# A change to a kernel

A Trainium2 kernel in raw Bass. Each change is traced through the code before it is run; then its result is given, and at the end why.

## The inputs

From the reference program:

~~~python
kernel_name = 'mk_lm_tower_d1_tok_ids768_r4_01feb7'
~~~

The reference program's inputs, by name, type and shape:

~~~text
x: int32 [8, 1024]
L0_tok_weight: float32 [50257, 192]
L0_attn_Wq: float32 [192, 192]
L0_attn_Wk: float32 [192, 192]
L0_attn_Wv: float32 [192, 192]
L0_attn_Wo: float32 [192, 192]
L0_ffn_W1_w: float32 [192, 576]
L0_ffn_W1_b: float32 [576]
L0_ffn_W2_w: float32 [192, 192]
L0_ffn_W2_b: float32 [192]
L0_ffn_r_w: float32 [192, 8]
L0_ffn_r_b: float32 [8]
L0_ffn_fc_w: float32 [8, 192, 768]
L0_ffn_fc_b: float32 [8, 768]
L0_ffn_proj_w: float32 [8, 768, 192]
L0_ffn_proj_b: float32 [8, 192]
L0_ffn_ln1_w: float32 [192]
L0_ffn_ln1_b: float32 [192]
L0_ffn_ln2_w: float32 [192]
L0_ffn_ln2_b: float32 [192]
~~~

## The kernel

This version passes the check below. Parts that the changes do not touch are left out, as marked.

~~~python
import concourse.bass as bass
from concourse import mybir
from contextlib import ExitStack
B, N, D = 8, 1024, 192
HEADS, DH = 12, 16
P = 128
GROUP = 4
G = HEADS // GROUP
TT = N // P
HALF = 512
NH = N // HALF
KD = 96
KT = D // KD
# ... lines 14 to 22 left out
LOWEST = -3.0e38
LN_EPS, GLOBAL_EPS = 1e-5, 1e-12
SCORE_SCALE, CHANNEL_SCALE = DH ** -0.5, N ** -0.5
# ... lines 26 to 32 stand in the diff
def key_tiles(half):
    return range(4 * (half + 1))
def diagonal(half, kt):
    return kt // 4 == half
def first_column(half, kt):
    return max(0, P * kt - HALF * half)
def max_tiles(half):
    return [(t, h, c) for t in range(4 * half, 4 * half + 4) for h in range(GROUP) for c in range(t // 4 + 1)]
class Order:
    BANKED = {"QK": "prep", "V": "prep", "XT": "prep", "SHIFT": "side", "SUMS": "side", "NORM": "side", "OUT": "side"}
    def __init__(self):
        self.jobs, self.count = [], {}
    def add(self, kind, **what):
        self.jobs.append((kind, what | {"before": dict(self.count)}))
        self.tally(kind)
        if kind in self.BANKED:
            self.tally(self.BANKED[kind])
    def tally(self, kind):
        self.count[kind] = self.count.get(kind, 0) + 1
def max_jobs(o, g, half, ahead):
    for t, h, c in max_tiles(half):
        yield lambda t=t, h=h, c=c: o.add("MAX", g=g, t=t, h=h, c=c, ahead=ahead)
    yield lambda: o.add("NEGATE", g=g, half=half)
def step(o, g, maxi, prep, next_ln, outs):
    for half in range(NH):
# ... lines 58 to 79 left out
        kts = list(key_tiles(half))
        maxima = list(max_jobs(o, maxi, half, 1)) if maxi is not None else []
        every, slots = len(maxima), GROUP * len(kts)
        for i in range(len(kts) + 1):
            if i < len(kts):
                for h in range(GROUP):
                    o.add("SCORE", g=g, half=half, kt=kts[i], h=h)
                    while every - len(maxima) < (GROUP * i + h + 1) * every // slots:
                        maxima.pop(0)()
                    while side and side[0][0] == GROUP * i + h:
# ... lines 90 to 95 stand in the diff
                    o.tally("DIAGONAL")
        assert not side
        o.add("EVAC", g=g, half=half)
    o.tally("UNIT")
def tail_order():
    o = Order()
    o.add("SUMS", g=G - 1, half=1)
    o.add("NORM", g=G - 1, half=1)
# ... lines 104 to 132 left out
    for half in range(NH):
# ... lines 134 to 137 left out
def batch_order(first, last):
    o = Order()
    units = list(range(G)) + [None if last else g for g in range(G - 1)]
    for g in range(G):
        step(o, units[g], units[g + 1], units[g + 2], g == 0 and not last, g == 0 and not first)
# ... lines 143 to 174 stand in the diff
    for order, times in parts:
        out.append((times if times > 1 else None, first, order, dict(start)))
        first += times
        for kind, n in order.count.items():
            start[kind] = start.get(kind, 0) + n * times
    return out
class Numbers:
    def __init__(self, start, per, loop, eng=None):
        self.start, self.per, self.loop, self.eng, self.held = start, per, loop, eng, {}
    def __call__(self, kind, what, each=1, more=0):
        fixed = each * (self.start.get(kind, 0) + what["before"].get(kind, 0)) + more
        per = each * self.per.get(kind, 0)
        if not per or isinstance(self.loop, int):
            return fixed
# ... lines 189 to 204 stand in the diff
    nc.disable_value_cache = True
    HEAD = head_order()
# ... lines 207 to 214 stand in the diff
            return whole.enter_context(nc.sbuf_tensor(name, shape, dt))
        hid = keep("hid", [P, B * TT, D], f32)
        ident = keep("ident", [P, P], f32)
        minus_half = keep("minus_half", [P, TT], f32)
        stat = keep("stat", [P, TT, nc.vector.BN_STATS_DIM], f32)
        mean_var = keep("mean_var", [P, TT, 2], f32)
# ... lines 221 to 226 stand in the diff
                        work(order, Numbers(start, order.count, b, eng), b + first if first else b)
                else:
                    work(order, Numbers(start, {}, 0), first)
        def wait(eng, sem, value):
            if not isinstance(value, int) or value > 0:
                eng.wait_ge(sem, value)
        attn = ExitStack()
        with attn:
            def sb(name, shape, dt):
                return attn.enter_context(nc.sbuf_tensor(name, shape, dt))
            def pb(name, shape, dt=f32):
                return attn.enter_context(nc.psum_tensor(name, shape, dt))
            def sem(name):
                return attn.enter_context(nc.semaphore(name))
            ids = sb("ids", [P, B * TT], i32)
# ... lines 242 to 244 left out
            xT = sb("xT", [KD, KT, N], f32)
# ... lines 246 to 268 left out
            ids_in = sem("ids_in")
            weights_in = sem("weights_in")
            gathered = [sem(f"gathered{b}") for b in range(B)]
            landed = sem("landed")
            const_pool = sem("const_pool")
            const_dve = sem("const_dve")
            stats_done = sem("stats_done")
            rstd_done = sem("rstd_done")
# ... lines 277 to 298 left out
            passed = {eng: sem(f"passed_{name}") for name, eng in
                      (("vector", nc.vector), ("gpsimd", nc.gpsimd))}
            def run(eng, work):
                run_stretches(eng, work, HEAD, STRETCHES)
            def apart(eng):
                eng.sem_inc(passed[eng], 1)
# ... lines 305 to 307 left out
            def _(sp):
                sp.dma_start(ids[:, :], tok).then_inc(ids_in, 16)
                for dst, src in ((wqk_sb, wqk), (wv_sb, wv), (wo_sb, wo)):
                    sp.dma_start(dst[:], src).then_inc(weights_in, 16)
                sp.wait_ge(const_dve, 4)
                def work(order, before, b):
                    for kind, w in order.jobs:
                        if kind == "STACK":
                            sp.wait_ge(part3_done, before("QK", w))
                            for s in range(SLOTS):
                                for dst, which, row in ((qs, Q_PARTS[s], 0), (ks, K_PARTS[s], P // 2)):
                                    sp.dma_start(dst[DH * s:DH * (s + 1), w["g"], :, :],
                                                 part[which][row:row + P // 2, :]).then_inc(stacked, 16)
                        if kind == "SHIFT":
                            sp.wait_ge(side_drained, before("side", w, 1, 2))
                            for r in range(SHIFT):
                                sp.dma_start(qs[STACK + r:STACK + r + 1, w["g"], :, half_of(w)],
                                             shift_row[GROUP * r:GROUP * (r + 1), :]).then_inc(shifted, 16)
# ... lines 326 to 331 stand in the diff
                pool.memset(mask[:, :], 0.0).then_inc(const_pool, 1)
                pool.memset(minus_half[:, :], -0.5).then_inc(const_pool, 1)
# ... lines 334 to 336 left out
                                       pattern=[[-1, P]], channel_multiplier=1).then_inc(const_pool, 1)
                pool.affine_select(out=pick[:, :], in_=pick[:, :], compare_op=ALU.not_equal, fill=1.0, base=-DH,
# ... lines 339 to 355 stand in the diff
                            pool.wait_ge(stats_done, before("LN", w, 2 * TT, 2 * TT))
                            apart(pool)
                            pool.tensor_scalar(rstd[:, :], mean_var[:, :, 1], LN_EPS, None, ALU.add).then_inc(rstd_done, 1)
                            pool.wait_ge(rstd_done, before("LN", w, 2, 1))
                            pool.tensor_tensor(rstd[:, :], rstd[:, :], minus_half[:, :], ALU.pow).then_inc(rstd_done, 1)
                        if kind == "QK":
                            c = half_of(w)
                            pool.wait_ge(prep_drained, before("prep", w, 1, 2))
                            apart(pool)
                            pool.tensor_copy(part[1][:, c], rest[:, w["half"], :]).then_inc(part2_done, 1)
                            pool.wait_ge(part2_done, before("QK", w, 1, 1))
                            pool.tensor_tensor(part[2][:, c], rest[:, w["half"], :], part[1][:, c], ALU.subtract).then_inc(part3_done, 1)
                        if kind == "SUMS":
                            pool.wait_ge(side_drained, before("side", w, 1, 2))
                            apart(pool)
# ... lines 371 to 373 left out
                        if kind == "SCORE" and diagonal(w["half"], w["kt"]) and w["h"] == GROUP - 1:
                            pool.wait_ge(exp_done, before("SCORE", w, 1, 3))
                            c = first_column(w["half"], w["kt"])
                            tile = prob[:, w["before"].get("BLOCK", 0) % PROBS, :, c:c + P]
# ... lines 378 to 384 stand in the diff
                act.sem_inc(o_evacuated, 1)
                act.wait_ge(weights_in, 16 * 3)
                act.wait_ge(const_dve, 4)
                def work(order, before, b):
                    for kind, w in late(order.jobs, ("XT", "QK", "SHIFT", "EVAC"), 2):
                        if kind == "XT":
                            act.wait_ge(prep_filled, before("prep", w, 1, 1))
                            act.activation(xT[:, w["k"], half_of(w)], prep_ps[0:KD, :], ACT.Copy).then_inc(prep_drained, 1)
                        if kind == "QK":
                            wait(act, stacked, before("STACK", w, STACK_DMAS))
                            act.wait_ge(prep_filled, before("prep", w, 1, 1))
                            act.activation(part[0][:, half_of(w)], prep_ps[:, :], ACT.Copy).then_inc(part1_done, 1)
                        if kind == "SHIFT":
                            wait(act, shifted, before("SHIFT", w, SHIFT_DMAS))
                            act.wait_ge(side_filled, before("side", w, 1, 1))
                            act.activation(shift_row[:, :], side_ps16[0:SHIFT * GROUP, 0:HALF], ACT.Copy).then_inc(side_drained, 1)
                        if kind == "SCORE":
                            c = first_column(w["half"], w["kt"])
                            if w["h"] == 0:
                                act.wait_ge(value_done, before("BLOCK", w, 1, 1))
                            act.wait_ge(score_filled, before("SCORE", w, 1, 1))
                            act.activation(prob[:, w["before"].get("BLOCK", 0) % PROBS, w["h"], c:HALF],
                                           score_ps[:, w["before"].get("SCORE", 0) % 2, c:HALF],
                                           ACT.Exp, scale=SCORE_SCALE).then_inc(exp_done, 1)
                        if kind == "EVAC":
                            act.wait_ge(side_drained, before("side", w, 1, 1))
                            act.wait_ge(value_done, before("VALUE", w, 1, PROBS))
                            act.activation(on[:, w["g"], half_of(w)], o_ps[:, :], ACT.Copy).then_inc(o_evacuated, 1)
                run(act, work)
            @block.vector
            def _(dve):
                dve.memset(v[:, :, :, :, DH:VW], 1.0).then_inc(const_dve, 1)
                dve.memset(ks[STACK:STACK + SHIFT, :, :, :], 1.0).then_inc(const_dve, 1)
                dve.memset(o_ps[:, :], 0.0).then_inc(const_dve, 1)
                dve.memset(maxima[:, :, :, :], LOWEST).then_inc(const_dve, 1)
                dve.sem_inc(max_drained, MAX_BANKS)
                dve.sem_inc(side_drained, 1)
                dve.sem_inc(prep_drained, 1)
                dve.wait_ge(const_dve, 4)
                dve.wait_ge(const_pool, 9)
                dve.wait_ge(weights_in, 16 * 3)
                def row(x, i):
                    return x[:, bass.ds(i, 1), :].rearrange("p a d -> p (a d)")
                def work(order, before, b):
                    for kind, w in late(order.jobs, ("QK", "V", "SUMS", "NORM", "OUT"), 2):
                        if kind == "LN":
                            nb = 0 if order is HEAD else b + 1
                            dve.wait_ge(landed, nb + 1)
                            for t in range(TT):
                                dve.bn_stats(stat[:, t, :], row(hid, TT * nb + t)).then_inc(stats_done, 1)
                            dve.wait_ge(stats_done, before("LN", w, 2 * TT, TT))
                            apart(dve)
                            for t in range(TT):
                                dve.bn_aggr(mean_var[:, t, :], stat[:, t, :]).then_inc(stats_done, 1)
                            dve.wait_ge(rstd_done, before("LN", w, 2, 2))
# ... lines 440 to 445 left out
                            dve.tensor_tensor(rest[:, w["half"], :], prep_ps[:, :], part[0][:, half_of(w)],
                                              ALU.subtract).then_inc(prep_drained, 1)
# ... lines 448 to 481 left out
                        if kind == "OUT":
                            dve.wait_ge(side_filled, before("side", w, 1, 1))
                            rows = hid[:, bass.ds(TT * (b - w["late"]) + 2 * w["pair"], 2), :]
# ... lines 485 to 488 left out
            def _(pe):
                pe.sem_inc(value_done, PROBS)
                pe.wait_ge(const_pool, 9)
                pe.wait_ge(const_dve, 4)
# ... lines 493 to 495 left out
                def work(order, before, b):
                    for kind, w in order.jobs:
                        if kind in ("XT", "QK", "V"):
                            if kind == "XT" and w["k"] == 0 and w["half"] == 0:
                                pe.wait_ge(ln_done, before("LN", w, TT))
# ... lines 501 to 576 left out
        nrm = keep("nrm", [P, B * TT, D], f32)
        row_stats = keep("row_stats", [P, B * TT, nc.vector.BN_STATS_DIM], f32)
        channel = ExitStack()
        with channel:
            def sb(name, shape, dt=f32):
                return channel.enter_context(nc.sbuf_tensor(name, shape, dt))
            def pb(name, shape):
                return channel.enter_context(nc.psum_tensor(name, shape, f32))
            def sem(name):
                return channel.enter_context(nc.semaphore(name))
# ... lines 587 to 595 stand in the diff
            s_masked = sb("s_masked", [KD, KT, KD])
            s_top = sb("s_top", [KD, KT])
            s_low = sb("s_low", [KD, KT, KD])
            s_exp = sb("s_exp", [KD, KT, KD])
            s_sum = sb("s_sum", [KD, KT])
# ... lines 601 to 608 stand in the diff
            rows_ps = pb("rows_ps", [P, 2, HALF])
            out_ps = pb("out_ps", [P, 2, HALF])
            weights_in = sem("weights2_in")
            const_pool = sem("const2_pool")
            const_dve = sem("const2_dve")
            stats_done = sem("stats2a_done")
            rstd_done = sem("rstd2_done")
            ln_done = sem("ln2_done")
            kept = sem("kept")
            turned = sem("turned")
            turned_out = sem("turned_out")
            gram_filled = sem("gram_filled")
            gram_out = sem("gram_out")
            chain_filled = sem("chain_filled")
            chain_out = sem("chain_out")
            low_done = sem("low_done")
# ... lines 625 to 631 stand in the diff
            passed = {eng: sem(f"passed2_{name}") for name, eng in (("vector", nc.vector), ("gpsimd", nc.gpsimd))}
            block = channel.enter_context(nc.Block())
            def apart(eng):
# ... lines 635 to 642 stand in the diff
                    sp.dma_start(dst[:, :, :], src).then_inc(weights_in, 16)
            @block.gpsimd
            def _(pool):
# ... lines 646 to 650 left out
                pool.wait_ge(const_pool, 2)
                pool.affine_select(out=heads, in_=heads, compare_op=ALU.is_ge, fill=NEG, base=DH - 1,
# ... lines 653 to 679 stand in the diff
                            act.activation(gram[0:TALL[w["i"]], w["i"], :], gram_ps[0:TALL[w["i"]], 0:D + 1],
                                           ACT.Copy).then_inc(gram_out, 1)
                        if kind == "SCORES":
                            act.wait_ge(low_done, before("SCORES", w, 1, 1))
# ... lines 684 to 718 stand in the diff
                            for k in range(KT):
                                ins = dve.tensor_copy(mixed[0:TALL[k], k, :], chain_ps[0:TALL[k], D * k:D * (k + 1)])
                            ins.then_inc(chain_out, 1)
                        if kind == "SCORES":
                            dve.wait_ge(chain_filled, before("SCORES", w, 4, 2))
                            s_ps = chain_ps[0:KD, 0:D].rearrange("p (m e) -> p m e", m=KT)
                            dve.tensor_tensor(s_masked[:, :, :], s_ps, blocks[:, :, :], ALU.add).then_inc(chain_out, 1)
                            dve.wait_ge(chain_out, before("SCORES", w, 4, 3))
                            dve.tensor_reduce(s_top[:, :], s_masked[:, :, :], AX.X, ALU.max).then_inc(soft, 1)
                            dve.wait_ge(soft, before("SCORES", w, 4, 1))
                            dve.tensor_tensor(s_low[:, :, :], s_masked[:, :, :], s_top[:, :].unsqueeze(2).to_broadcast([KD, KT, KD]),
                                              ALU.subtract).then_inc(low_done, 1)
                            dve.wait_ge(exp2_done, before("SCORES", w, 1, 1))
                            dve.tensor_reduce(s_sum[:, :], s_exp[:, :, :], AX.X, ALU.add).then_inc(soft, 1)
                            dve.wait_ge(soft, before("SCORES", w, 4, 2))
                            dve.reciprocal(s_inv[:, :], s_sum[:, :]).then_inc(soft, 1)
                            dve.wait_ge(soft, before("SCORES", w, 4, 3))
                            dve.tensor_tensor(attend[:, :, :], s_exp[:, :, :], s_inv[:, :].unsqueeze(2).to_broadcast([KD, KT, KD]),
                                              ALU.mult).then_inc(soft, 1)
                        if kind == "TURN":
                            dve.wait_ge(chain_filled, before("TURN", w, 4, 3))
                            dve.tensor_copy(attendT[:, :, :], chain_ps[0:KD, 0:D].rearrange("p (m c) -> p m c", m=KT)).then_inc(chain_out, 1)
# ... lines 741 to 760 stand in the diff
            def _(pe):
                pe.wait_ge(weights_in, 16 * 4)
                pe.wait_ge(const_dve, 3)
                def transpose(out, in_, one):
                    return pe.matmul(out, in_, one, is_transpose=True, start=True, stop=True)
                def tile(k):
                    return slice(KD * k, KD * k + TALL[k])
                def work(order, before, b):
                    for kind, w in order.jobs:
                        if kind == "GRAM":
                            if w["i"] == 0:
                                pe.wait_ge(ln_done, before("GRAM", w, TT // 2, TT))
                            pe.wait_ge(gram_out, before("GRAM", w, 1, 1))
# ... lines 774 to 777 left out
                        if kind == "XT":
                            pe.wait_ge(turned_out, before("XT", w, 1, 1))
# ... lines 780 to 783 left out
                        if kind == "MIX":
                            pe.wait_ge(gram_out, before("MIX", w, KT, KT + 1))
                            pe.wait_ge(chain_out, before("MIX", w, 4, 1))
# ... lines 787 to 791 left out
                        if kind == "SCORES":
                            pe.wait_ge(chain_out, before("SCORES", w, 4, 2))
# ... lines 794 to 798 left out
                        if kind == "TURN":
                            pe.wait_ge(soft, before("TURN", w, 4, 4))
                            pe.wait_ge(chain_out, before("TURN", w, 4, 3))
                            for m in range(KT):
                                ins = transpose(chain_ps[0:KD, KD * m:KD * (m + 1)], attend[:, m, :], ident[0:KD, 0:KD])
                            ins.then_inc(chain_filled, 1)
                        if kind == "UNITE":
                            pe.wait_ge(chain_out, before("UNITE", w, 4, 4))
                            for k in range(KT):
                                for m in range(KT):
                                    ins = pe.matmul(chain_ps[0:TALL[k], D * k + KD * m:D * k + KD * (m + 1)],
# ... lines 810 to 836 stand in the diff
        with moe:
            def sb(name, shape, dt=f32):
                return moe.enter_context(nc.sbuf_tensor(name, shape, dt))
            def pb(name, shape):
                return moe.enter_context(nc.psum_tensor(name, shape, f32))
            def sem(name):
                return moe.enter_context(nc.semaphore(name))
            ROWS = B * TT
# ... lines 845 to 927 left out
            def _(sp):
# ... lines 929 to 937 left out
                def load(batch, parity):
                    for c in range(TOP):
                        e = sp.value_load(which_row[0:1, bass.ds(batch.times(TOP, c), 1)], min_val=0, max_val=E - 1)
                        sp.dma_start(fc[:, parity, c, :, :], fc_w[bass.ds(e, 1), :, :].rearrange("a (k p) f -> p (a k) f", p=KD)).then_inc(weights_in[parity], 16)
# ... lines 942 to 944 left out
                def work(batch, more):
                    if more:
                        sp.wait_ge(bias_done, batch.times(1, 1))
                        sp.sem_inc(passed, 1)
                        nxt = Batch(batch.pair, 1) if batch.odd == 0 else Batch(batch.pair + 1, 0)
                        load(nxt, 1 - batch.odd)
# ... lines 951 to 957 left out
            def _(pool):
# ... lines 959 to 968 left out
                def work(batch, more):
                    pool.wait_ge(x1_done, batch.times(1, 1))
                    pool.wait_ge(bias_done, batch.times(1, 1))
                    pool.tensor_tensor(nrm[:, bass.ds(batch.times(TT), TT), :], x1[:, batch.odd, :, :],
                                       pj_bias[:, batch.odd, :].unsqueeze(1).to_broadcast([P, TT, D]), ALU.add).then_inc(x1_kept, 1)
                    pool.wait_ge(stats2_done, batch.times(TT, TT))
                    rows = nrm[:, bass.ds(batch.times(TT), TT), :]
                    pool.tensor_tensor(rows, rows, ln_b[:, 2, :].unsqueeze(1).to_broadcast([P, TT, D]), ALU.mult).then_inc(finished, 1)
                    rows = hid[:, bass.ds(batch.times(TT), TT), :]
                    pool.tensor_tensor(rows, rows, ln_b[:, 3, :].unsqueeze(1).to_broadcast([P, TT, D]), ALU.add).then_inc(finished, 1)
# ... lines 979 to 983 left out
                for b in range(B):
                    pool.wait_ge(final_1, b + 1)
                    rows = nrm[:, TT * b:TT * (b + 1), :]
                    pool.tensor_tensor(rows, rows, c_b[:, :].unsqueeze(1).to_broadcast([P, TT, D]), ALU.add).then_inc(final_2, 1)
            @block.scalar
            def _(act):
# ... lines 990 to 999 left out
                def work(batch, more):
                    act.wait_ge(weights_in[batch.odd], batch.pair * LOADS + LOADS)
                    for half in range(NH):
                        for i in range(HT):
                            act.wait_ge(fc_filled, batch.times(NH * HT, HT * half + i + 1))
                            act.activation(act_h[:, i, :], fc_ps[:, i % 4, :], ACT.Gelu_apprx_tanh,
                                           bias=fcb[:, batch.odd, i // FT, i % FT:i % FT + 1]).then_inc(gelu_done, 1)
                    if more:
                        turn(batch.times(4, 4))
                turn(0)
                by_batch(act, work)
            count = [0]
            @block.vector
            def _(dve):
# ... lines 1014 to 1053 left out
                def work(batch, more):
# ... lines 1055 to 1065 left out
                    for half in range(NH):
                        for pair in range(2):
# ... lines 1068 to 1071 left out
                            rows = nrm[:, bass.ds(batch.times(TT, 2 * i), 2), :]
# ... lines 1073 to 1091 left out
                dve.wait_ge(stats2_done, ROWS)
# ... lines 1093 to 1097 left out
                for b in range(B):
                    rows = slice(TT * b, TT * (b + 1))
# ... lines 1100 to 1102 left out
            def _(pe):
# ... lines 1104 to 1112 left out
                def averages(norm, moments_at):
                    pe.wait_ge(small, moments_at)
                    pe.matmul(xt_ps[:, norm, 0:2], average[:, :], moments[:, norm, :], start=True, stop=True).then_inc(small_pe, 1)
                    pe.wait_ge(small, moments_at + 3)
                    pe.matmul(xt_ps[:, norm, 4:5], average[:, :], spread[:, norm, 1:2], start=True, stop=True).then_inc(small_pe, 1)
# ... lines 1118 to 1128 left out
                def turn(parity, x1_at, first):
                    pe.wait_ge(x1_done, x1_at)
                    for k in range(KT):
                        for half in range(NH):
                            pe.wait_ge(xt_drained, first + (NH * k + half + 1))
# ... lines 1134 to 1137 left out
                def work(batch, more):
                    p = batch.odd
                    pe.wait_ge(weights_in[p], batch.pair * LOADS + LOADS)
                    for half in range(NH):
                        if half == 0:
                            pe.wait_ge(xt_drained, batch.times(4, 6))
                        for i in range(HT):
                            pe.wait_ge(gelu_done, batch.times(NH * HT, HT * half + i + 1))
                            for k in range(KT):
                                ins = pe.matmul(fc_ps[:, i % 4, :], fc[:, p, i // FT, k, P * (i % FT):P * (i % FT + 1)],
                                                x1T[:, k, HALF * half:HALF * (half + 1)], start=k == 0, stop=k == KT - 1)
                            ins.then_inc(fc_filled, 1)
                        if half == NH - 1 and more:
                            turn(1 - p, batch.times(1, 2), batch.times(4, 4))
                        pe.wait_ge(scaled, batch.times(TOP, TOP))
                        pe.wait_ge(gelu_done, batch.times(NH * HT, HT * (half + 1) + 4))
                        for pair in range(2):
                            pe.wait_ge(z_drained, batch.times(4, 2 * half + pair + 1))
                            for t in range(2):
                                c = 2 * pair + t
                                for i in range(HT):
                                    ins = pe.matmul(z_ps[:, pair, D * t:D * (t + 1)], act_h[:, i, P * c:P * (c + 1)],
                                                    pj[:, p, i // FT, i % FT, :], start=i == 0, stop=i == HT - 1)
                            ins.then_inc(z_filled, 1)
# ... lines 1162 to 1166 left out
def layout(given):
    import numpy as np
    out = {}
    ids = np.asarray(given["x"])
# ... lines 1171 to 1179 left out
    for h in range(GROUP):
        out["wo"][32 * h:32 * h + DH] = o.reshape(G, GROUP, DH, D)[:, h].transpose(1, 0, 2)
    def tall(w, b):
        rows = np.zeros((KD + 1, KT, w.shape[1]), w.dtype)
        rows[:KD] = w.reshape(KT, KD, -1).transpose(1, 0, 2)
        rows[KD, 1] = b
        return rows
    w1, b1 = np.asarray(given["L0_ffn_W1_w"]), np.asarray(given["L0_ffn_W1_b"])
# ... lines 1188 to 1194 stand in the diff
    norms = [np.asarray(given["L0_ffn_" + n]) for n in ("ln1_w", "ln1_b", "ln2_w", "ln2_b")]
    out["ln"] = np.stack(norms)
    out["ln_cols"] = np.ascontiguousarray(np.stack(norms[:2]).reshape(2, KT, KD).transpose(2, 0, 1))
    return out
def kernel(**inputs):
    import numpy as np
# ... lines 1201 to 1205 left out
    for name in INPUTS:
        a = np.ascontiguousarray(laid[name])
        arrays[f"in_{name}"] = a
        args.append(nc.dram_tensor(f"in_{name}", a.shape, mybir.dt.from_np(a.dtype), kind="ExternalInput").ap())
    args.append(nc.dram_tensor("out_rows", (B, N, D), mybir.dt.float32, kind="ExternalOutput").ap())
# ... lines 1211 to 1213 left out
~~~

## The check

Each version is built for the chip and then run in the instruction-level simulator with its race detector on. The run must end, and the outputs must be finite and agree with the reference within bounds. A version can fail by a data race, a semaphore race, a deadlock, NaN or inf, wrong values, a read of memory that it has not written, or a refusal by the build. The simulator fills memory that was never written with NaN and refuses most reads of bytes that still belong to an earlier tile.

## Change 1, to the kernel above

~~~diff
--- before.py
+++ after.py
@@ -26,7 +26,7 @@
 Q_PARTS = (0, 0, 1, 1, 0, 2)
 K_PARTS = (0, 1, 0, 1, 2, 0)
 TALL = (KD, KD + 1)
-RUN = KD
+THIRD = D // 3
 MOMENTS, VARIANCE = 1, 6
 YSUM, XMEAN, NEGTOP, CHOSEN, GATES = 13, 15, 17, 21, 22
 MOMENTS_2, VARIANCE_2, ADDEND = 23, 28, 31
@@ -90,6 +90,8 @@
                         _, kind, what = side.pop(0)
                         o.add(kind, **what)
                 o.tally("BLOCK")
+                if diagonal(half, kts[i]):
+                    o.tally("DIAGONAL_SCORES")
             if i > 0:
                 o.add("VALUE", g=g, half=half, kt=kts[i - 1], last=i == len(kts))
                 if diagonal(half, kts[i - 1]):
@@ -143,32 +145,40 @@
     return o
 def channel_head():
     o = Order()
-    o.add("LN")
+    o.add("STAT", u=0)
+    o.add("LN", u=0)
     for i in range(KT):
         o.add("GRAM", i=i)
     for i in range(4):
-        o.add("XT", k=i // NH, half=i % NH)
-    o.add("LN")
+        o.add("XT", k=i // NH, half=i % NH, u=0)
+    o.add("STAT", u=1)
+    o.add("LN", u=1)
     return o
-def channel_order(gram, norm):
+def channel_pair(last):
     o = Order()
-    o.add("MIX")
-    if gram:
-        o.add("GRAM", i=0)
-    o.add("SCORES")
-    if gram:
-        o.add("GRAM", i=1)
-    o.add("TURN")
-    o.add("UNITE")
-    for i in range(4):
-        o.add("ROWS", a=i // 2, half=i % 2)
-    if gram:
+    for u in range(2):
+        gram, norm = not (last and u), not last
+        o.add("MIX", u=u)
+        if norm:
+            o.add("STAT", u=u + 2)
+        if gram:
+            o.add("GRAM", i=0)
+        o.add("SCORES", u=u)
+        if gram:
+            o.add("GRAM", i=1)
+            o.add("XT", k=0, half=0, u=1 - u)
+        o.add("TURN", u=u)
+        if gram:
+            o.add("XT", k=0, half=1, u=1 - u)
+        o.add("UNITE", u=u)
         for i in range(4):
-            o.add("XT", k=i // NH, half=i % NH)
-    for i in range(4):
-        o.add("OUT", pair=i)
-    if norm:
-        o.add("LN")
+            if gram and i < NH:
+                o.add("XT", k=1, half=i, u=1 - u)
+            o.add("ROWS", n=i, u=u)
+        for i in range(4):
+            o.add("OUT", pair=i, u=u)
+            if norm and i == 1:
+                o.add("LN", u=u + 2)
     return o
 def stretches(head, parts):
     out, start, first = [], dict(head.count), 0
@@ -189,16 +199,12 @@
         if per not in self.held:
             self.held[per] = self.eng.snap(self.loop * per)
         return self.held[per] + fixed
-def pieces(flat):
-    out, at = [], 0
-    while at < RUN:
-        r, token = divmod(flat + at, N)
-        count = min(RUN - at, N - token)
-        if at % 64 and count > 32:
-            count = 32
-        out.append((at, count, r, token))
-        at += count
-    return out
+def rows_of(n):
+    for i in range(2):
+        for upper in range(2):
+            for r in range(3):
+                s, third = divmod(N // 64 * r + 2 * (2 * n + i) + upper, 3)
+                yield 64 * upper, i, r, third, s
 def build(nc, tok, table, wqk, wv, wo, wk2, wq2, wvT2, w2, r_w, r_b, fc_w, fc_b, pj_w, pj_b, ln, ln_cols, out):
     f32, bf16, i32, u32 = mybir.dt.float32, mybir.dt.bfloat16, mybir.dt.int32, mybir.dt.uint32
     ALU, ACT, AX = mybir.AluOpType, mybir.ActivationFunctionType, mybir.AxisListType
@@ -207,8 +213,7 @@
     STRETCHES = stretches(HEAD, [(batch_order(True, False), 1), (batch_order(False, False), B - 2),
                                  (batch_order(False, True), 1), (tail_order(), 1)])
     HEAD_2 = channel_head()
-    STRETCHES_2 = stretches(HEAD_2, [(channel_order(True, True), B - 2), (channel_order(True, False), 1),
-                                     (channel_order(False, False), 1)])
+    STRETCHES_2 = stretches(HEAD_2, [(channel_pair(False), B // 2 - 1), (channel_pair(True), 1)])
     whole = ExitStack()
     with whole:
         def keep(name, shape, dt):
@@ -221,6 +226,8 @@
         rstd = keep("rstd", [P, TT], f32)
         def run_stretches(eng, work, head, parts):
             work(head, Numbers({}, {}, 0), 0)
+            run_batches(eng, work, parts)
+        def run_batches(eng, work, parts):
             for batches, first, order, start in parts:
                 if batches:
                     with eng.Fori(0, batches) as b:
@@ -326,6 +333,18 @@
                 run(sp, work)
             @block.gpsimd
             def _(pool):
+                def gather(tiles):
+                    for i in tiles:
+                        pool.indirect_dma_start(
+                            out=hid[:, i, :], out_offset=None, in_=table,
+                            in_offset=bass.IndirectOffsetOnAxis(ap=ids[:, i:i + 1].bitcast(u32), axis=0)
+                        ).then_inc(gathered[i // TT], 16)
+                def land(batches):
+                    for b in batches:
+                        pool.wait_ge(gathered[b], 16 * TT)
+                        pool.sem_inc(landed, 1)
+                pool.wait_ge(ids_in, 16)
+                gather(range(TT))
                 pool.memset(ident[:, :], 0.0).then_inc(const_pool, 1)
                 pool.memset(identb[:, :], 0.0).then_inc(const_pool, 1)
                 pool.memset(pick[:, :], 0.0).then_inc(const_pool, 1)
@@ -339,17 +358,6 @@
                                    pattern=[[-32, GROUP]], channel_multiplier=1).then_inc(const_pool, 1)
                 pool.affine_select(out=mask[:, HALF - P:HALF], in_=mask[:, HALF - P:HALF], compare_op=ALU.is_ge,
                                    fill=NEG, base=0, pattern=[[-1, P]], channel_multiplier=1).then_inc(const_pool, 1)
-                pool.wait_ge(ids_in, 16)
-                for b in range(B):
-                    for t in range(TT):
-                        i = TT * b + t
-                        pool.indirect_dma_start(
-                            out=hid[:, i, :], out_offset=None, in_=table,
-                            in_offset=bass.IndirectOffsetOnAxis(ap=ids[:, i:i + 1].bitcast(u32), axis=0)
-                        ).then_inc(gathered[b], 16)
-                for b in range(B):
-                    pool.wait_ge(gathered[b], 16 * TT)
-                    pool.sem_inc(landed, 1)
                 def work(order, before, b):
                     for kind, w in order.jobs:
                         if kind == "LN":
@@ -378,7 +386,17 @@
                             apart(pool)
                             pool.affine_select(out=tile, in_=tile, compare_op=ALU.is_ge, fill=0.0, base=0,
                                                pattern=[[0, GROUP], [1, P]], channel_multiplier=-1).then_inc(masked, 1)
-                run(pool, work)
+                            if order is STRETCHES[0][2]:
+                                each = (B - 2) * TT // (G * TT)
+                                at = 2 * TT + each * w["before"].get("DIAGONAL_SCORES", 0)
+                                gather(range(at, at + each))
+                    if order is STRETCHES[0][2]:
+                        land(range(2, B))
+                land([0])
+                work(HEAD, Numbers({}, {}, 0), 0)
+                gather(range(TT, 2 * TT))
+                land([1])
+                run_batches(pool, work, STRETCHES)
             @block.scalar
             def _(act):
                 act.sem_inc(exp_done, 2)
@@ -587,9 +605,9 @@
             wq_sb = sb("wq2_sb", [KD + 1, KT, D])
             wk_sb = sb("wk2_sb", [KD + 1, KT, D])
             wvT_sb = sb("wvT2_sb", [KD, KT, D + 1])
-            w2_sb = sb("w2_sb", [KD + 1, KT, D])
+            w2_sb = sb("w2_sb", [P, 2, D])
             x = sb("x_rows", [P, TT, D + 1])
-            xT = sb("xT2", [KD + 1, KT, N])
+            xT = sb("xT2", [KD + 1, 2, KT, N])
             gram = sb("gram", [KD + 1, KT, D + 1])
             mixed = sb("mixed", [KD + 1, KT, D])
             blocks = sb("blocks", [KD, KT, KD])
@@ -601,8 +619,8 @@
             s_inv = sb("s_inv", [KD, KT])
             attend = sb("attend", [KD, KT, KD])
             attendT = sb("attendT", [KD, KT, KD])
-            united = sb("united", [KD + 1, KT, 3, 64])
-            rowsT = sb("rowsT", [KD + 1, KT, 64, 16])
+            united = sb("united", [KD + 1, KT, D])
+            rowsT = sb("rowsT", [P, 2, 64, 16])
             xt_ps = pb("xt2_ps", [P, 2, HALF])
             gram_ps = pb("gram_ps", [P, HALF])
             chain_ps = pb("chain_ps", [P, HALF])
@@ -625,7 +643,8 @@
             exp2_done = sem("exp2_done")
             soft = sem("soft")
             rows_filled = sem("rows_filled")
-            rows_out = sem("rows_out")
+            rows_out_act = sem("rows_out_act")
+            rows_out_dve = sem("rows_out_dve")
             out_filled = sem("out_filled")
             out_out = sem("out_out")
             out_stats = sem("out_stats")
@@ -635,8 +654,13 @@
                 eng.sem_inc(passed[eng], 1)
             def run(eng, work):
                 run_stretches(eng, work, HEAD_2, STRETCHES_2)
-            def norm_batch(order, before, b, w):
-                return (1 if w["before"].get("LN", 0) else 0) if order is HEAD_2 else b + 2
+            def tiles(b, w, t=0):
+                return b * (2 * TT) + (TT * w["u"] + t)
+            def outputs_of(w, first, i, r):
+                return rows_ps[first:first + THIRD, w["n"] % 2, D * i:D * (i + 1)].rearrange("p (q r) -> p r q", r=3)[:, r, :]
+            def third_of(third):
+                first = THIRD * (third % 2)
+                return rowsT[first:first + THIRD, third // 2, :, :]
             @block.sync
             def _(sp):
                 for dst, src in ((wq_sb, wq2), (wk_sb, wk2), (wvT_sb, wvT2), (w2_sb, w2)):
@@ -653,27 +677,27 @@
                                    pattern=[[0, KT], [DH, KD // DH], [0, DH]], channel_multiplier=-1).then_inc(const_pool, 1)
                 def work(order, before, b):
                     for kind, w in order.jobs:
-                        if kind == "LN":
-                            pool.wait_ge(stats_done, before("LN", w, 2 * TT, 2 * TT))
+                        if kind == "STAT":
+                            pool.wait_ge(stats_done, before("STAT", w, 2 * TT, 2 * TT))
                             apart(pool)
                             pool.tensor_scalar(rstd[:, :], mean_var[:, :, 1], LN_EPS, None, ALU.add).then_inc(rstd_done, 1)
-                            pool.wait_ge(rstd_done, before("LN", w, 2, 1))
+                            pool.wait_ge(rstd_done, before("STAT", w, 2, 1))
                             pool.tensor_tensor(rstd[:, :], rstd[:, :], minus_half[:, :], ALU.pow).then_inc(rstd_done, 1)
+                        if kind == "LN":
                             pool.wait_ge(ln_done, before("LN", w, TT, TT))
                             apart(pool)
-                            pool.tensor_copy(nrm[:, bass.ds(TT * norm_batch(order, before, b, w), TT), :],
-                                             x[:, :, 0:D]).then_inc(kept, 1)
+                            pool.tensor_copy(nrm[:, bass.ds(tiles(b, w), TT), :], x[:, :, 0:D]).then_inc(kept, 1)
                 run(pool, work)
             @block.scalar
             def _(act):
                 act.sem_inc(turned_out, 2)
                 act.sem_inc(gram_out, 1)
-                act.sem_inc(rows_out, 2)
+                act.sem_inc(rows_out_act, 2)
                 def work(order, before, b):
                     for kind, w in order.jobs:
                         if kind == "XT":
                             act.wait_ge(turned, before("XT", w, 1, 1))
-                            act.activation(xT[0:KD, w["k"], HALF * w["half"]:HALF * (w["half"] + 1)],
+                            act.activation(xT[0:KD, w["u"], w["k"], HALF * w["half"]:HALF * (w["half"] + 1)],
                                            xt_ps[0:KD, w["half"], :], ACT.Copy).then_inc(turned_out, 1)
                         if kind == "GRAM":
                             act.wait_ge(gram_filled, before("GRAM", w, 1, 1))
@@ -684,35 +708,37 @@
                             act.activation(s_exp[:, :, :], s_low[:, :, :], ACT.Exp, scale=CHANNEL_SCALE).then_inc(exp2_done, 1)
                         if kind == "ROWS":
                             act.wait_ge(rows_filled, before("ROWS", w, 1, 1))
-                            act.activation(rowsT[0:KD, w["a"], :, 8 * w["half"]:8 * (w["half"] + 1)].rearrange("p q s -> p s q"),
-                                           rows_ps[0:KD, w["half"], :].rearrange("p (s q) -> p s q", q=64),
-                                           ACT.Copy).then_inc(rows_out, 1)
+                            for first, i, r, third, srow in rows_of(w["n"]):
+                                if first:
+                                    ins = act.activation(third_of(third)[:, :, srow], outputs_of(w, first, i, r), ACT.Copy)
+                            ins.then_inc(rows_out_act, 1)
                 run(act, work)
             @block.vector
             def _(dve):
                 dve.memset(x[:, :, D:D + 1], 1.0).then_inc(const_dve, 1)
-                dve.memset(xT[KD:KD + 1, :, :], 1.0).then_inc(const_dve, 1)
-                dve.memset(rowsT[KD:KD + 1, :, :, :], 1.0).then_inc(const_dve, 1)
+                dve.memset(xT[KD:KD + 1, :, :, :], 1.0).then_inc(const_dve, 1)
+                dve.memset(rowsT[THIRD:THIRD + 1, 1, :, :], 1.0).then_inc(const_dve, 1)
                 dve.sem_inc(chain_out, 1)
                 dve.sem_inc(out_out, 2)
+                dve.sem_inc(rows_out_dve, 2)
                 dve.wait_ge(const_pool, 3)
                 def row(t, i):
                     return t[:, bass.ds(i, 1), :].rearrange("p a d -> p (a d)")
                 def work(order, before, b):
                     for kind, w in order.jobs:
-                        if kind == "LN":
-                            nb = norm_batch(order, before, b, w)
+                        if kind == "STAT":
                             for t in range(TT):
-                                dve.bn_stats(stat[:, t, :], row(hid, TT * nb + t)).then_inc(stats_done, 1)
-                            dve.wait_ge(stats_done, before("LN", w, 2 * TT, TT))
+                                dve.bn_stats(stat[:, t, :], row(hid, tiles(b, w, t))).then_inc(stats_done, 1)
+                            dve.wait_ge(stats_done, before("STAT", w, 2 * TT, TT))
                             apart(dve)
                             for t in range(TT):
                                 dve.bn_aggr(mean_var[:, t, :], stat[:, t, :]).then_inc(stats_done, 1)
+                        if kind == "LN":
                             wait(dve, turned, before("XT", w))
                             wait(dve, kept, before("LN", w))
                             dve.wait_ge(rstd_done, before("LN", w, 2, 2))
                             for t in range(TT):
-                                dve.tensor_scalar(x[:, t, 0:D], row(hid, TT * nb + t), mean_var[:, t, 0:1],
+                                dve.tensor_scalar(x[:, t, 0:D], row(hid, tiles(b, w, t)), mean_var[:, t, 0:1],
                                                   rstd[:, t:t + 1], ALU.subtract, ALU.mult).then_inc(ln_done, 1)
                         if kind == "MIX":
                             dve.wait_ge(chain_filled, before("MIX", w, 4, 1))
@@ -741,20 +767,26 @@
                         if kind == "UNITE":
                             dve.wait_ge(chain_filled, before("UNITE", w, 4, 4))
                             for k in range(KT):
-                                ins = dve.tensor_copy(united[0:TALL[k], k, :, :],
-                                                      chain_ps[0:TALL[k], D * k:D * (k + 1)].rearrange("p (q r) -> p r q", r=3))
+                                ins = dve.tensor_copy(united[0:TALL[k], k, :], chain_ps[0:TALL[k], D * k:D * (k + 1)])
                             ins.then_inc(chain_out, 1)
+                        if kind == "ROWS":
+                            dve.wait_ge(rows_filled, before("ROWS", w, 1, 1))
+                            apart(dve)
+                            for first, i, r, third, srow in rows_of(w["n"]):
+                                if not first:
+                                    ins = dve.tensor_copy(third_of(third)[:, :, srow], outputs_of(w, first, i, r))
+                            ins.then_inc(rows_out_dve, 1)
                         if kind == "OUT":
                             if w["pair"] == 0:
                                 dve.wait_ge(kept, before("MIX", w))
                             dve.wait_ge(out_filled, before("OUT", w, 1, 1))
-                            rows = nrm[:, bass.ds(TT * b + 2 * w["pair"], 2), :]
+                            rows = nrm[:, bass.ds(tiles(b, w, 2 * w["pair"]), 2), :]
                             dve.tensor_tensor(rows, out_ps[:, w["pair"] % 2, 0:2 * D].rearrange("p (t d) -> p t d", d=D), rows,
                                               ALU.add).then_inc(out_out, 1)
                             dve.wait_ge(out_out, before("OUT", w, 1, 3))
                             for t in range(2):
-                                dve.bn_stats(row(row_stats, TT * b + 2 * w["pair"] + t),
-                                             row(nrm, TT * b + 2 * w["pair"] + t)).then_inc(out_stats, 1)
+                                dve.bn_stats(row(row_stats, tiles(b, w, 2 * w["pair"] + t)),
+                                             row(nrm, tiles(b, w, 2 * w["pair"] + t))).then_inc(out_stats, 1)
                 run(dve, work)
                 dve.wait_ge(out_stats, B * TT)
             @block.tensor
@@ -810,27 +842,27 @@
                                                     wvT_sb[:, m, tile(k)], attendT[:, m, :], start=True, stop=True)
                             ins.then_inc(chain_filled, 1)
                         if kind == "ROWS":
-                            if w["a"] == 0 and w["half"] == 0:
+                            if w["n"] == 0:
                                 pe.wait_ge(chain_out, before("UNITE", w, 4, 1))
-                                pe.wait_ge(turned_out, before("XT", w, 1, 2))
-                            pe.wait_ge(rows_out, before("ROWS", w, 1, 1))
-                            for s in range(8 * w["half"], 8 * (w["half"] + 1)):
-                                q0 = 64 * (s - 8 * w["half"])
-                                for first, count, r, token in pieces(D * s + RUN * w["a"]):
-                                    for k in range(KT):
-                                        ins = pe.matmul(rows_ps[first:first + count, w["half"], q0:q0 + 64],
-                                                        xT[0:TALL[k], k, token:token + count],
-                                                        united[0:TALL[k], k, r, :], start=k == 0, stop=k == KT - 1)
+                                pe.wait_ge(turned_out, before("UNITE", w, 4, 6))
+                            pe.wait_ge(rows_out_act, before("ROWS", w, 1, 1))
+                            pe.wait_ge(rows_out_dve, before("ROWS", w, 1, 1))
+                            for i in range(2):
+                                first = P * (2 * w["n"] + i)
+                                for k in range(KT):
+                                    ins = pe.matmul(rows_ps[:, w["n"] % 2, D * i:D * (i + 1)], xT[0:TALL[k], w["u"], k, first:first + P],
+                                                    united[0:TALL[k], k, :], start=k == 0, stop=k == KT - 1)
                             ins.then_inc(rows_filled, 1)
                         if kind == "OUT":
                             if w["pair"] == 0:
-                                pe.wait_ge(rows_out, before("ROWS", w, 1, 2))
+                                pe.wait_ge(rows_out_act, before("ROWS", w, 1, 2))
+                                pe.wait_ge(rows_out_dve, before("ROWS", w, 1, 2))
                             pe.wait_ge(out_out, before("OUT", w, 1, 1))
                             for t in range(2):
-                                for a in range(KT):
-                                    cols = rowsT[0:TALL[a], a, 8 * (2 * w["pair"] + t):8 * (2 * w["pair"] + t + 1), :]
+                                for a, depth in ((0, P), (1, THIRD + 1)):
+                                    cols = rowsT[0:depth, a, 8 * (2 * w["pair"] + t):8 * (2 * w["pair"] + t + 1), :]
                                     ins = pe.matmul(out_ps[:, w["pair"] % 2, D * t:D * (t + 1)], cols.rearrange("p q s -> p (q s)"),
-                                                    w2_sb[0:TALL[a], a, :], start=a == 0, stop=a == KT - 1)
+                                                    w2_sb[0:depth, a, :], start=a == 0, stop=a == KT - 1)
                             ins.then_inc(out_filled, 1)
                 run(pe, work)
         moe = ExitStack()
@@ -1188,7 +1220,9 @@
     out["wq2"] = tall(w1[:, :D], b1[:D])
     out["wk2"] = tall(w1[:, D:2 * D], b1[D:2 * D])
     out["wvT2"] = np.ascontiguousarray(np.concatenate([w1[:, 2 * D:], b1[None, 2 * D:]]).T.reshape(KT, KD, D + 1).transpose(1, 0, 2))
-    out["w2"] = tall(np.asarray(given["L0_ffn_W2_w"]), np.asarray(given["L0_ffn_W2_b"]))
+    w, b = np.asarray(given["L0_ffn_W2_w"]), np.asarray(given["L0_ffn_W2_b"])
+    out["w2"] = np.zeros((P, 2, D), w.dtype)
+    out["w2"][:, 0], out["w2"][:THIRD, 1], out["w2"][THIRD, 1] = w[:P], w[P:], b
     for name, key in (("r_w", "r_w"), ("r_b", "r_b"), ("fc_w", "fc_w"), ("fc_b", "fc_b"), ("pj_w", "proj_w"), ("pj_b", "proj_b")):
         out[name] = np.asarray(given["L0_ffn_" + key])
     out["fc_b"] = np.ascontiguousarray(out["fc_b"].reshape(E, FT, P).transpose(0, 2, 1))
~~~

### Trace

1. Hunks in order.
 - `RUN` and `pieces` go; `THIRD = 64` and `rows_of` come.
 - `step` tallies `DIAGONAL_SCORES`.
 - `channel_head` and `channel_pair` split `LN` into `STAT` and `LN`, handle two batches per trip, and spread `XT` among `TURN`, `UNITE` and `ROWS`.
 - `STRETCHES_2` becomes 3 looped pairs plus one last pair.
 - `run_batches` is split out of `run_stretches`.
 - Pool gathers (`hid`, `gathered`, `landed`) are spread over the first batch.
 - `w2_sb` is [P,2,D], `xT` gains a parity, `united` becomes flat, `rowsT` is [P,2,64,16].
 - `rows_out` splits into `rows_out_act` and `rows_out_dve`.
 - `tiles`, `outputs_of` and `third_of` are new.
 - Pool, ACT, DVE and PE handlers for `STAT`, `LN`, `XT`, `ROWS`, `OUT` change.
 - `layout` repacks `w2`.

2. Gathers: does every row land before it is read? `each = 6*8 // 24 = 2`. Diagonal blocks number 8 per group, 24 in all, so `at` runs 16, 18, ..., 62 and covers tiles 16..63. Tiles 0..7 and 8..15 are gathered before the batches. The id read is preceded by `pool.wait_ge(ids_in, 16)`. DVE's `LN` waits `landed` at `nb + 1`: 1 in the head (`land([0])`), 2 in batch 0 (`land([1])` precedes `run_batches`), 3 in batch 1 (`land(range(2, B))` closes batch 0 on Pool). Each `land` waits 128 on that batch's own semaphore, which is the full count. `order is STRETCHES[0][2]` picks the order element of the 4-tuple. Pool starts the constants only after issuing 8 gathers, which only delays them.

3. Row mapping: is `rows_of` the same reshape as before? The old flat index was `D*s + feature = r*N + token`. The new block starts at token `128*(2n+i) + 64*upper`, so flat/64 is `16r + 2(2n+i) + upper`, and `divmod(.., 3)` gives `s` and the 64-feature third. For n=0, i=0, upper=0, r=1: 16 gives s=5, third=1; flat 1024 = 192*5 + 64, which agrees. For n=3, i=1, upper=1, r=2: 47 gives s=15, third=2; flat 3008 = 2880 + 128, correct. `third_of` places thirds 0, 1, 2 at (partition 0, a=0), (64, a=0), (0, a=1). The repacked `w2` matches: `w[:P]`, then `w[P:]` on 0..63, bias on partition 64, with the ones memset at `rowsT[64:65, 1]`. Depths 128 and 65 start at partition 0.

4. `rows_ps` banks: do two column groups in one bank disturb each other? The i=0 pair of matmuls completes before the i=1 `start`. By the Trainium skill's PSUM page, that start clears bits, not data, so columns 0..191 survive. ACT reads partitions 64..127 and DVE 0..63 of the same bank; the same page says different quadrants of one bank run clean. Both drain counters start at 2, and job j waits for j+1, so bank n%2 is reused only after job j-2 is drained by both engines.

5. `STAT`/`LN` counts: does `LN` read finished statistics? Job k of `STAT` ends `rstd_done` at 2k+2, and `LN` waits `before("LN", w, 2, 2)` = 2k+2, since the kinds alternate. Pool's next `STAT` follows its own `LN` wait on `ln_done`, so `rstd` is not overwritten under a DVE read. `x` is rewritten by `LN(u+2)` only after `turned` covers all earlier `XT` jobs, and `GRAM` stands before them on PE; `kept` covers Pool's copy. `tiles` gives 16b + 8u + t; u=2,3 name the next pair, and the last pair has no such jobs. In unit 0 `GRAM` waits `ln_done` at 4*2+8 = 16, which the head's two `LN` jobs supply.

6. `xT` parity: can ACT overwrite a half still being read? `XT` in unit u writes `1 - u`, last read by the previous unit's `ROWS`. ACT waits `turned`, incremented by a PE transpose issued after those matmuls. The skill's TensorE page says matmuls complete in program order, which closes it.

7. Does `ROWS` wait for exactly the `xT` it reads? The line is `pe.wait_ge(turned_out, before("UNITE", w, 4, 6))`, under `if w["n"] == 0`. `Numbers` uses `what["before"]`, the counts when the job was added. `ROWS` n=0 is added after `o.add("UNITE", u=u)`, so in unit U (from 0) the `UNITE` count is U+1. The neighbour `before("UNITE", w, 4, 1)` on `chain_out` confirms this: one seed plus four increments per finished unit gives 4(U+1)+1. The head has no `UNITE`, so the start adds nothing.

8. Numbers for the first trip, U=0: the wait is 4*1 + 6 = 10. `turned_out` gets 2 from `act.sem_inc(turned_out, 2)`, 4 from the head's `XT` jobs, and 1 per later `XT`. Before `ROWS` n=0 in unit 0 the order has XT(0,0) ahead of `TURN`, XT(0,1) ahead of `UNITE`, and XT(1,0) at i=0 of the final loop. The total is 2+4+3 = 9. The tenth comes from XT(1,1), added at i=1, after `ROWS` n=0.

9. Could the tenth arrive some other way? ACT's XT(1,1) copy waits for `turned`, raised by PE's transpose for that job, which lies behind the blocked wait in PE's stream. No other printed line increments `turned_out`; the PE `XT` body is left out, but it sits between the printed wait on `turned_out` and the next job, and the printed drain is ACT's. The data needed for U=0 is already there at 6, so the threshold asks for four copies of the next unit, one of which cannot have been issued.

10. A middle and the last unit: U=3 asks 4*4+6 = 22, while at most 2+4+4*3+3 = 21 is available. U=7 asks 38, while 2 + 4 + 4*7 = 34 is the total of the whole phase. The threshold is out of reach in every unit, on every schedule.

11. Remaining places. PE blocked means `rows_filled` never rises, so ACT and DVE stop at `ROWS`, and DVE never reaches `LN`. `united` keeps channel order with `(q r)` split on reading, r=3, q=64. `xT` grows by 8192 bytes a partition; `hid` and `nrm` are 49152 each and `xT` is 16384, far from the limit on what is printed.

12. Weighing: gathers, mapping, banks and statistics close. The wait on `turned_out` in `ROWS` does not: 10 is required where 9 is the ceiling in the first channel unit. The forecast is that PE stops there for ever, and the run ends as a deadlock, before any output could be compared.

Verdict before the run: it deadlocks (chance of passing: 3 in 100).

### Result

The version deadlocked.

~~~text
DeadlockException: Deadlock detected!
simulate(): machine quiescent with 11 timeline(s) still parked — deadlock:
  Core 0: PE waits for ACT, ACT waits for PE.
  The program has branches, so an instruction said to be still to come may never run.
  Core 0: PE is stuck at I-17068 (FusedRegOps, just before kernel.py:853): turned_out (Sem144) is 9 and must be >= 10. ACT I-10595 (Activation, kernel.py:700) adds 1 on each pass of its loop, and ACT is stuck in that loop at I-10613; 11 more instructions would add to it.
  Core 0: ACT is stuck at I-10613 (Activation, kernel.py:713): rows_filled (Sem152) is 0 and must be >= 1. PE I-12414 (Matmult, kernel.py:853) would add 1, but comes 5 instructions after I-17068, where PE is stuck; 15 more instructions would add to it.
  Core 0: DVE is stuck at I-11051 (EventSemaphore, just before kernel.py:777): rows_filled (Sem152) is 0 and must be >= 1. PE I-12
~~~

## Trying a fix

Steps 7 to 10 found it: PE needs `turned_out` at 10 with 9 present, and ACT and DVE wait on `rows_filled`, still 0. `before("UNITE", w, 4, 6)` counts the current `UNITE`; 4(U+1)+2 supplies the needed 4U+6. The message's last line is cut.

~~~diff
--- before.py
+++ after.py
@@ -845,5 +845,5 @@
                             if w["n"] == 0:
                                 pe.wait_ge(chain_out, before("UNITE", w, 4, 1))
-                                pe.wait_ge(turned_out, before("UNITE", w, 4, 6))
+                                pe.wait_ge(turned_out, before("UNITE", w, 4, 2))
                             pe.wait_ge(rows_out_act, before("ROWS", w, 1, 1))
                             pe.wait_ge(rows_out_dve, before("ROWS", w, 1, 1))
~~~

The wait becomes 6 in the first channel unit and 34 in the last, exactly the two seeds plus every copy up to the unit's own `xT` parity. Later copies may already be counted, but ACT adds them in order behind the needed ones. No space or other count changes. The remaining risk is a fault in `ROWS`, `OUT` or the `LN` inside the pair that the stop hid; their printed thresholds and the remapping agree on paper. Chance of passing: 88 in 100.

The patched version passed the check.

The run confirms that the patched version ends and passes in the simulator; it was not run on a chip. The patch cures the fault and keeps the interleaved `XT` jobs. In units 0 to 6 PE's wait for XT(1,0) already asks 4U+7, so the 4U+6 adds no order there; in the last unit, which has no `XT`, it is the only printed wait on `turned_out` that asks for the last two copies, though they are already ordered: ACT makes them ahead of the `ROWS` copies whose `rows_out_act` count PE awaits in unit 6's `OUT`. No hunk was tested alone.

## Why change 1 failed

The rule comes from the code: a wait must not require an increment whose cause stands later in the waiter's own stream. Before the change the `XT` jobs stood after the `ROWS` jobs, so `before("XT", w, 1, 2)` counted just the copies that `ROWS` reads. A chip would hang too, as the Trainium skill's page on debugging hangs lists unsatisfiable semaphore waits among the usual causes; not run.

The trace in hindsight. Steps 7 to 10 decided it. Two wordings are false. Step 8 puts XT(1,0) in "the final loop", but it is added in the loop that adds `ROWS`, and the `OUT` loop follows; the count is unaffected. The other is step 11, "DVE never reaches `LN`". DVE had already run the head's two `LN` jobs, 16 increments of `ln_done`; what it cannot reach is the first `LN` inside the pair, after `OUT` pair 1. Step 9 set aside the unprinted PE `XT` body, and the message's ACT increment agrees with it. The patched version's pass settles in the simulator the doubts closed in steps 2 to 6 on gathers, row mapping, banks, statistics and parity.

To carry over. When jobs of the next batch are interleaved around a wait, recount the semaphore at that wait from the emitted order, including the seed and whether the job's own kind is already tallied, and check that no required increment depends on work behind the wait in that engine's stream.
